# A change to a kernel

A Trainium2 kernel in Tile. Each change is traced through the code before it is run; then its result is given, and at the end why.

## The inputs

From the reference program:

~~~python
kernel_name = 'mk_conv_attn_hybrid_d2_conv_nchw128_096a44'
~~~

The reference program's inputs, by name, type and shape:

~~~text
x: float32 [32, 128, 56, 56]
L0_conv_dw_kernel: float32 [128, 1, 7, 7]
L0_conv_dw_bias: float32 [128]
L0_conv_ln_gamma: float32 [128]
L0_conv_ln_beta: float32 [128]
L0_conv_Wg: float32 [128, 8]
L0_conv_bg: float32 [8]
L0_conv_W1: float32 [8, 128, 512]
L0_conv_b1: float32 [8, 512]
L0_conv_W2: float32 [8, 512, 128]
L0_conv_b2: float32 [8, 128]
L0_conv_layer_scale: float32 [128, 1, 1]
L1_attn_w_qkv: float32 [128, 384]
L1_attn_b_qkv: float32 [384]
L1_attn_w_proj: float32 [128, 128]
L1_attn_b_proj: float32 [128]
L1_ffn_gate_w: float32 [64, 128]
L1_ffn_gate_b: float32 [64]
L1_ffn_weight1: float32 [64, 129, 512]
L1_ffn_weight2: float32 [64, 513, 128]
~~~

## The kernel

This version passes the check below. Parts that the changes do not touch are left out, as marked.

~~~python
from contextlib import ExitStack
import concourse.bass as bass
import concourse.tile as tile
from concourse import mybir
from concourse.masks import make_identity
from concourse._compat import with_exitstack
F32 = mybir.dt.float32
I32 = mybir.dt.int32
U32 = mybir.dt.uint32
AF = mybir.ActivationFunctionType
ALU = mybir.AluOpType
AX = mybir.AxisListType
PSUM = bass.MemoryType.PSUM
DRAM = bass.MemoryType.DRAM
P = 128
GJ = 7
GT = P * GJ
KS = 7
PAD = 3
@with_exitstack
def conv_attn_hybrid_kernel(
    ctx: ExitStack,
# ... lines 23 to 44 left out
):
    nc = tc.nc
    N, C, H, W = x.shape
    HW = H * W
    T = N * HW
    E = Wg.shape[1]
    FF = W1.shape[2]
    NF = FF // P
    CAP = int(1.25 * T / E)
    RW = C + 1 + E
    GR = 16
    NSET = E * (E + 1) // 2
    NONE = -(-(T + NSET * (GR - 1)) // GR) * GR
    ROWS = NONE + GR
    SB = 4
    NH = 8
    HD = C // NH
# ... lines 62 to 64 left out
    NK = N // 2
    NG = T // GT
    GPP = 2 * HW // GT
    TC = T // P
    assert C == P and N % 2 == 0 and (2 * HW) % GT == 0 and CAP % GR == 0 and E == 8
    assert T < 2**24 and ROWS < 2**24
    dram = ctx.enter_context(tc.tile_pool(name="dram", bufs=1, space=DRAM))
    conv_d = dram.tile([N, C, HW], F32, name="conv_d")
    t_d = dram.tile([T, C], F32, name="t_d")
    xb_d = dram.tile([ROWS, RW], F32, name="xb_d")
    t2_d = dram.tile([N, C, HW], F32, name="t2_d")
    mk_d = dram.tile([N, E2, HW], F32, name="mk_d")
    al_d = dram.tile([T], F32, name="al_d")
    fo_d = dram.tile([N, E2, C], F32, name="fo_d")
    band_d = dram.tile([C, KS * 2 * H], F32, name="band_d")
    const = ctx.enter_context(tc.tile_pool(name="const", bufs=1))
    ident = const.tile([P, P], F32, name="ident")
    make_identity(nc, ident)
    ones = const.tile([P, P], F32, name="ones")
    nc.vector.memset(ones, 1.0)
    turn = const.tile([C, C], F32, name="turn")
# ... lines 86 to 92 left out
    most = const.tile([C, 1], F32, name="most")
# ... lines 94 to 98 left out
    eps = const.tile([P, 2], F32, name="eps")
    nc.vector.memset(eps[:, 0:1], 1e-6)
    nc.vector.memset(eps[:, 1:2], 1e-5)
    def group_rows(d, g):
        return d[g * GT : (g + 1) * GT, :].rearrange("(j p) c -> p j c", p=P)
    def over(t, n):
        return t.unsqueeze(2).to_broadcast([t.shape[0], t.shape[1], n])
    def across(t, n):
        return t.unsqueeze(1).to_broadcast([t.shape[0], n, t.shape[1]])
    def segments(gl):
        got, t0 = [], gl * GT
        while t0 < (gl + 1) * GT:
            im = t0 // HW
            n = min((gl + 1) * GT, (im + 1) * HW) - t0
            got.append((im, t0 - im * HW, t0 - gl * GT, n))
            t0 += n
        return got
    def by_tile(t):
        return t.rearrange("c (j p) -> c j p", p=P)
    def inverse(pool, ss, e, name, bufs, r):
        st = pool.tile([P, 3, GJ], F32, name=name, bufs=bufs)
        v, y, a = (st[:, i, :] for i in range(3))
        nc.scalar.activation(v, ss, AF.Identity, bias=eps[:, e : e + 1], scale=1.0 / C)
        nc.scalar.activation(y, v, AF.Ln)
        nc.scalar.activation(y, y, AF.Exp, scale=-0.5)
        yield
        nc.gpsimd.tensor_tensor(a, v, y, ALU.mult)
        nc.gpsimd.tensor_tensor(a, a, y, ALU.mult)
        nc.gpsimd.tensor_scalar(a, a, -0.5, 1.5, ALU.mult, ALU.add)
        nc.gpsimd.tensor_tensor(r, y, a, ALU.mult)
        yield
    class InOrder:
        def __init__(self, engine):
            self.engine, self.last = engine, None
        def __getattr__(self, name):
            def issue(*a, **k):
                r = getattr(self.engine, name)(*a, **k)
                if self.last is not None:
                    tc.add_manual_dep(
                        r.ins, self.last,
                        mybir.DependencyInfo(
                            mybir.DependencyClass.NoSync, mybir.DependencyReason.DATA
                        ),
                        reason="order of the text",
                    )
                self.last = r.ins.name
                return r
            return issue
    def run(steps):
        for _ in steps:
            pass
    def in_turn(works):
        works, going = iter(works), []
        while True:
            new = next(works, None)
            if new is not None:
                going.append(new)
            if not going:
                return
            going = [w for w in going if next(w, run) is not run]
    WP = W + 2 * PAD
    HP = P // 2
    NB = N // 2
    WH, CH = W // 2, C // 2
    NE, NO = (KS + 1) // 2, KS // 2
    BL = (KS - 1) * 2 * H + H
    HH, QP = H // 2, P // 4
    assert H <= HP and N % 2 == 0 and W % 2 == 0 and NB * (WH + 1) * 4 <= 2048
    assert H % 2 == 0 and HH <= QP
    with tc.tile_pool(name="cv_c", bufs=1) as cc, tc.tile_pool(
        name="cv", bufs=3
    ) as cv, tc.tile_pool(name="cv_p", bufs=8, space=PSUM) as cvp:
        wt = cc.tile([C, KS, KS], F32, name="wt")
        nc.sync.dma_start(wt.rearrange("c a b -> c (a b)"), dw_kernel.rearrange("c o a b -> c (o a b)"))
        gp = cc.tile([C, KS, 2 * H], F32, name="gp")
# ... lines 174 to 177 left out
        bias = cc.tile([P, C], F32, name="bias")
        nc.sync.dma_start(bias, dw_bias.partition_broadcast(P))
        nbuf = 3
        bands = [cc.tile([P, KS, 2 * H], F32, name=f"band{i}") for i in range(nbuf)]
        turned_bands = [cc.tile([P, KS + NO, 2, QP], F32, name=f"br{i}") for i in range(nbuf)]
        xins = [cc.tile([P, N, WP], F32, name=f"xin{i}") for i in range(nbuf)]
# ... lines 184 to 188 left out
        def products(c, part):
            bt, xi, xs = turned_bands[c % nbuf], xins[c % nbuf], sums_of_x[c]
            wide = WH + (part == 1)
            pss = [cvp.tile([P, NB, wide], F32, name="cps") for r in range(2)]
# ... lines 193 to 212 left out
        for c in range(CH):
# ... lines 214 to 232 left out
            xs = sums_of_x[c] = cv.tile([P, N, WP // 2], F32, name="xs")
# ... lines 234 to 237 left out
            ot = cv.tile([P, NB, 2, W], F32, name="ot", bufs=3)
            for r in range(2):
                cr = r * CH + c
                ea = cv.tile([P, NB, WH], F32, name="ea", bufs=4)
# ... lines 242 to 263 left out
    RO = C + C + E
    CHUNKS = ((0, 4), (4, GJ))
    chosen = ExitStack()
    ch = chosen.enter_context(tc.tile_pool(name="ch", bufs=1))
    rst = ch.tile([P, TC], F32, name="rst")
    lgs = ch.tile([P, TC, E], F32, name="lgs")
    share = ch.tile([P, TC], F32, name="share")
    negl = ch.tile([P, TC], F32, name="negl")
    kept = ch.tile([P, TC, E], F32, name="kept")
    NQ = 4
    NGR = CAP // GR + E
    NBIG = NGR // P
    NREST = NQ * (NGR - NBIG * P)
    NBLK = NBIG - (-NREST // P)
    assert NREST % 16 == 0
    pi = ch.tile([P, E, NBLK], I32, name="pi")
    code = ch.tile([P, E, E], F32, name="code")
    nc.gpsimd.memset(code, -1.0)
    upper = ch.tile([P, E, E], F32, name="upper")
# ... lines 283 to 288 left out
    base = ch.tile([P, E, E], F32, name="base")
    FQ = GR - 1
    FW = E
    assert FQ * FW <= P
    fill = ch.tile([P, E * E // FW], I32, name="fill")
    lane = ch.tile([P, 2], I32, name="lane")
# ... lines 295 to 297 left out
    lanef = ch.tile([P, 2], F32, name="lanef")
    nc.vector.tensor_copy(lanef, lane)
    count = ch.tile([P, P // E], F32, name="count")
    for i in range(P // E):
        nc.gpsimd.memset(count[:, i : i + 1], float(i))
    own = ch.tile([P, E], F32, name="own")
    nc.vector.tensor_scalar(own, count[:, :E], lanef[:, 0:1], None, ALU.is_equal)
    place = ch.tile([P, P // E], F32, name="place")
    nc.vector.tensor_scalar(place, count, lanef[:, 1:2], None, ALU.is_equal)
    bet = ch.tile([C, 1], F32, name="bet")
    rw = ch.tile([C, RO], F32, name="rw")
    cb = ch.tile([P, C + E], F32, name="cb")
    pairs = ExitStack()
    pa_ = pairs.enter_context(tc.tile_pool(name="pairs", bufs=1))
    HALF = 2.0**23
    key = pa_.tile([P, E, TC], F32, name="key")
    less = pa_.tile([P, 1], F32, name="less")
    nc.vector.memset(less, -HALF)
    first_of = pa_.tile([P, E], F32, name="first_of")
    for e in range(E):
        nc.gpsimd.memset(first_of[:, e : e + 1], float(E - e))
    with tc.tile_pool(name="rt_c", bufs=1) as cc, tc.tile_pool(
        name="rt", bufs=6
    ) as rt, tc.tile_pool(name="rt_p", bufs=8, space=PSUM) as rtp:
# ... lines 322 to 324 left out
        gam = cc.tile([C, 1], F32, name="gam")
        nc.sync.dma_start(gam, ln_gamma.unsqueeze(1))
        nc.sync.dma_start(bet, ln_beta.unsqueeze(1))
        wg = cc.tile([C, E], F32, name="wg")
        nc.sync.dma_start(wg, Wg)
        bgt = cc.tile([P, E], F32, name="bgt")
        nc.sync.dma_start(bgt, bg.partition_broadcast(P))
        jm = cc.tile([C, C], F32, name="jm")
        nc.vector.tensor_scalar(jm, ident, 1.0 / C, None, ALU.subtract)
        raw = cc.tile([C, RO], F32, name="raw")
# ... lines 335 to 337 left out
        ps = rtp.tile([P, RO], F32, name="pa", tag="pc")
# ... lines 339 to 342 left out
        ps = rtp.tile([P, RO], F32, name="pa", tag="pc")
        nc.tensor.matmul(ps, jm, raw, start=True, stop=True)
        nc.vector.tensor_copy(rw, ps)
        CE = C + E
        jl = cc.tile([C, CE], F32, name="jl")
        nc.vector.tensor_copy(jl[:, :C], jm)
        nc.vector.tensor_copy(jl[:, C:], rw[:, C + C :])
        TB, UT = 3, 4 * GJ
        NC_, NU = -(-TC // TB), TC // UT
        assert TB * CE <= 512 and NU * UT == TC
        pe, ve, ac, gp = (InOrder(e) for e in (nc.tensor, nc.vector, nc.scalar, nc.gpsimd))
        ss = cc.tile([P, TC], F32, name="ss")
# ... lines 355 to 357 left out
        def load(g):
            pr, gl = divmod(g, GPP)
            ct = cts[g] = rt.tile([C, GT], F32, name="ct")
            for im, px, col, n in segments(gl):
                nc.sync.dma_start(ct[:, col : col + n], conv_d[2 * pr + im, :, px : px + n])
        def tiles_of(c):
            return range(c * TB, min((c + 1) * TB, TC))
        def centre(c):
            ps = banks[c] = rtp.tile([P, TB, CE], F32, name="pc")
            for i, t in enumerate(tiles_of(c)):
                g, j = divmod(t, GJ)
                pe.matmul(
                    ps[:, i, :], by_tile(cts[g])[:, j, :], jl, start=True, stop=True
                )
        def squares(c):
            ps, ts = banks[c], tiles_of(c)
            if c % 2 == 0 and len(ts) == TB:
                sq = sqs[c] = rt.tile([P, TB, C], F32, name="sqs", bufs=3)
                ac.activation(sq, ps[:, :, :C], AF.Square)
                return
            for i, t in enumerate(ts):
                sq = rt.tile([P, C], F32, name="sq", bufs=2)
                ac.activation(sq, ps[:, i, :C], AF.Square, accum_out=ss[:, t : t + 1])
        def raws(c):
            ps, ts = banks.pop(c), tiles_of(c)
            ve.tensor_copy(lgs[:, ts.start : ts.stop, :], ps[:, : len(ts), C:])
            if c in sqs:
                ve.tensor_reduce(
                    ss[:, ts.start : ts.stop], sqs.pop(c), AX.X, ALU.add
                )
        def cols(u):
            return slice(u * UT, (u + 1) * UT)
        def unit(u, name, shape=None):
            if (u, name) not in per:
                per[u, name] = rt.tile(shape or [P, UT], F32, name=name)
            return per[u, name]
        def inverse_root(u):
            v, y = unit(u, "v"), unit(u, "y")
            ac.activation(v, ss[:, cols(u)], AF.Identity, bias=eps[:, 0:1], scale=1.0 / C)
            ac.activation(y, v, AF.Ln)
            ac.activation(y, y, AF.Exp, scale=-0.5)
        def scaled(u):
            v, y, r, lg = unit(u, "v"), unit(u, "y"), rst[:, cols(u)], lgs[:, cols(u), :]
            gp.tensor_tensor(v, v, y, ALU.mult)
            gp.tensor_tensor(v, v, y, ALU.mult)
            gp.tensor_scalar(v, v, -0.5, 1.5, ALU.mult, ALU.add)
            gp.tensor_tensor(r, y, v, ALU.mult)
            gp.tensor_tensor(lg, lg, over(r, E), ALU.mult)
            gp.tensor_tensor(lg, lg, across(cb[:, C:], UT), ALU.add)
        def same(out, a, b):
            ve.tensor_tensor(out, a, over(b, E), ALU.is_equal)
        def ranked(w):
            gp.tensor_tensor(w, w, across(first_of, UT), ALU.mult)
        def first_marks(u):
            lg = lgs[:, cols(u), :]
            ve.tensor_reduce(unit(u, "m0"), lg, AX.X, ALU.max)
            same(unit(u, "w0", u3), lg, unit(u, "m0"))
        def first_ranks(u):
            ranked(unit(u, "w0"))
        def first_one(u):
            ve.tensor_reduce(unit(u, "i0"), unit(u, "w0"), AX.X, ALU.max)
            same(unit(u, "w0"), unit(u, "w0"), unit(u, "i0"))
        def others(u):
            rest = unit(u, "rest", u3)
            ve.scalar_tensor_tensor(
                rest, unit(u, "w0"), -3.0e38, lgs[:, cols(u), :], ALU.mult, ALU.add
            )
            ve.tensor_reduce(unit(u, "m1"), rest, AX.X, ALU.max)
        def second_marks(u):
            same(unit(u, "rest"), unit(u, "rest"), unit(u, "m1"))
        def second_ranks(u):
            ranked(unit(u, "rest"))
        def second_one(u):
            ve.tensor_reduce(unit(u, "i1"), unit(u, "rest"), AX.X, ALU.max)
            same(unit(u, "rest"), unit(u, "rest"), unit(u, "i1"))
        def both_ones(u):
            gp.tensor_tensor(unit(u, "rest"), unit(u, "rest"), unit(u, "w0"), ALU.add)
            gp.tensor_tensor(unit(u, "m1"), unit(u, "m1"), unit(u, "m0"), ALU.subtract)
        def shares_first(u):
            ac.activation(unit(u, "m1"), unit(u, "m1"), AF.Exp)
            ac.activation(negl[:, cols(u)], unit(u, "m0"), AF.Copy, scale=-1.0)
        def shares(u):
            m, p, sh_ = unit(u, "m1"), unit(u, "i0"), share[:, cols(u)]
            ve.tensor_scalar(m, m, 1.0, None, ALU.add)
            ve.reciprocal(sh_, m)
            ve.tensor_scalar(p, sh_, 0.5, 1.0, ALU.max, ALU.min)
            ve.tensor_scalar(p, p, 2.0 * HALF, None, ALU.mult)
        def keyed(u):
            w = unit(u, "rest")
            gp.tensor_tensor(w, w, over(unit(u, "i0"), E), ALU.mult)
        def key_kept(u):
            ac.activation(
                key[:, :, cols(u)], unit(u, "rest").rearrange("p t e -> p e t"),
                AF.Identity, bias=less,
            )
            for k in [k for k in per if k[0] == u]:
                del per[k]
# ... lines 455 to 476 left out
    with tc.tile_pool(name="sel", bufs=1) as se, tc.tile_pool(
        name="sel2", bufs=2
    ) as s2, tc.tile_pool(name="sel_p", bufs=2, space=PSUM) as sep:
        def total(cnt):
            ps = sep.tile([P, E], F32, name="tot")
            nc.tensor.matmul(ps, ones, cnt, start=True, stop=True)
            return ps
        pe, ve, ac, gp = (InOrder(e) for e in (nc.tensor, nc.vector, nc.scalar, nc.gpsimd))
        EH = E // 4
        thr = se.tile([P, E], F32, name="thr")
        halves = thr.rearrange("p (k h i) -> p h k i", k=2, h=2)
        more = se.tile([P, 2, EH], F32, name="more")
        nc.vector.memset(more[:, 0], 0.0)
        nc.vector.memset(more[:, 1], float(CAP) / P)
        junk = [se.tile([P, TC], F32, name=f"junk{i}") for i in range(2)]
        cut, under, tots = {}, {}, {}
        for h in range(2):
            cut[h] = s2.tile([P, 2, EH], F32, name=f"cut{h}")
            nc.vector.memset(cut[h], 2.0**23 - 0.5)
        def counts(b, h):
            cnt = s2.tile([P, 2, EH], F32, name=f"cnt{h}")
            ps = tots[h] = sep.tile([P, 2, EH], F32, name="tot")
# ... lines 499 to 502 left out
            under[h] = s2.tile([P, 2, EH], F32, name=f"under{h}")
# ... lines 504 to 519 left out
        def taken(b, h):
            up = s2.tile([P, 2, EH], F32, name=f"up{h}")
            ve.tensor_scalar(up, tots.pop(h), float(T - CAP), 2.0 ** (24 - b), ALU.is_le, ALU.mult)
            cut[h] = halves[:, h] if b == 24 else s2.tile([P, 2, EH], F32, name=f"cut{h}")
            gp.tensor_tensor(cut[h], up, under.pop(h), ALU.add)
# ... lines 525 to 528 left out
        later = se.tile([P, P], F32, name="later")
# ... lines 530 to 534 left out
        ones_c = se.tile([P, TC], F32, name="ones_c")
        nc.gpsimd.memset(ones_c, 1.0)
        one = se.tile([P, 1], F32, name="one")
        nc.gpsimd.memset(one, 1.0)
        negt = se.tile([P, E], F32, name="negt")
        nc.vector.tensor_scalar(negt, thr, -1.0, None, ALU.mult)
        ngt = se.tile([P, E], F32, name="ngt")
        eqs = []
        for e in range(E):
            k = key[:, e, :]
            eq = se.tile([P, TC], F32, name=f"eq{e}")
# ... lines 546 to 559 left out
        lack = se.tile([P, E], F32, name="lack")
        nc.vector.tensor_scalar(lack, total(ngt), float(-CAP), None, ALU.add)
        HC = TC // 2
        def ranks(src, add, name):
            pa = sep.tile([P, 2, 512], F32, name="col", bufs=1)
            pb = sep.tile([P, 2, 512], F32, name="aft", bufs=2)
# ... lines 566 to 569 left out
            run_ = s2.tile([P, TC], F32, name="run")
# ... lines 571 to 576 left out
            out = s2.tile([P, TC], F32, name=name)
# ... lines 578 to 587 left out
        S = E * E
        JB = P // E
        assert TC % JB == 0
        ps = sep.tile([P, JB, E], F32, name="gram", tag="tot")
# ... lines 592 to 596 left out
        sized = se.tile([P, JB, E], F32, name="sized")
        nc.vector.tensor_tensor(sized, ps, over(place, E), ALU.mult)
        part = se.tile([P, E], F32, name="part")
        nc.vector.tensor_reduce(part, sized.rearrange("p j e -> p e j"), AX.X, ALU.add)
        spread = se.tile([P, E, E], F32, name="spread")
        nc.vector.tensor_tensor(spread, over(own, E), across(part, E), ALU.mult)
        ps = sep.tile([P, E, E], F32, name="sizes", tag="tot")
        nc.tensor.matmul(ps, ones, spread, start=True, stop=True)
        size = se.tile([P, E, E], F32, name="size")
        nc.vector.tensor_copy(size, ps)
        def diagonal(t):
            return t.rearrange("p a b -> p (a b)")[:, :: E + 1]
        alone = se.tile([P, E], F32, name="alone")
# ... lines 610 to 614 left out
        ni = se.tile([P, E, E], I32, name="ni")
        nc.vector.tensor_scalar(ni, size, float(GR - 1), None, ALU.add)
        nc.vector.tensor_scalar(ni, ni, 4, None, ALU.logical_shift_right)
        num = se.tile([P, E, E], F32, name="num")
        nc.vector.tensor_copy(num, ni)
        gran = se.tile([P, E, E], F32, name="gran")
# ... lines 621 to 624 left out
        allg = se.tile([P, 1], F32, name="allg")
# ... lines 626 to 631 left out
        def either(t, name):
            two = se.tile([P, E, E], F32, name=name)
            nc.vector.tensor_tensor(two, t, t.rearrange("p a b -> p b a"), ALU.add)
            nc.vector.tensor_copy(diagonal(two), diagonal(t))
            return two
        both, lie = either(num, "both"), either(gran, "lie")
        firsts = se.tile([P, E, E + 1], F32, name="firsts")
# ... lines 639 to 642 left out
        steps = se.tile([P, E, E], F32, name="steps")
        nc.vector.tensor_copy(steps[:, :, 0:1], lie[:, :, 0:1])
        nc.vector.tensor_tensor(steps[:, :, 1:], lie[:, :, 1:], lie[:, :, : E - 1], ALU.subtract)
        order = se.tile([P, NBLK], I32, name="order")
        nc.gpsimd.iota(order, pattern=[[P, NBLK]], base=0, channel_multiplier=1)
        part_ = se.tile([P, 2, NBLK - NBIG], I32, name="part_")
# ... lines 649 to 652 left out
        odd = se.tile([P, NBLK - NBIG], F32, name="odd")
        nc.vector.tensor_copy(odd, part_[:, 1])
        nth = se.tile([P, NBLK], F32, name="nth")
# ... lines 656 to 658 left out
        far = se.tile(b4, F32, name="far")
# ... lines 660 to 665 left out
        ptr = se.tile([P, E, NBLK], F32, name="ptr")
        nc.vector.tensor_reduce(ptr, far, AX.X, ALU.add)
        nc.vector.tensor_tensor(ptr, ptr, nthb, ALU.add)
        has = se.tile([P, E, NBLK], F32, name="has")
# ... lines 670 to 679 left out
        def by_fill(t):
            return t.rearrange("p (i r) b -> p i (r b)", i=S // FW).unsqueeze(2).to_broadcast(f4)
        nc.vector.tensor_tensor(size, base, size, ALU.add)
        nc.vector.scalar_tensor_tensor(num, num, float(GR), base, ALU.mult, ALU.add)
        till = se.tile(f4, F32, name="till")
# ... lines 685 to 688 left out
        within = se.tile(f4, F32, name="within")
        nc.vector.tensor_tensor(within, till, by_fill(num), ALU.is_lt)
        nc.vector.tensor_tensor(till, till, within, ALU.mult)
        ps = sep.tile([P, S // FW], F32, name="ends", tag="tot")
# ... lines 693 to 699 left out
    with tc.tile_pool(name="sc_c", bufs=1) as cc, tc.tile_pool(
        name="sc", bufs=4
    ) as sc, tc.tile_pool(name="sc_p", bufs=2, space=PSUM) as scp:
        tok0 = cc.tile([P, GJ], I32, name="tok0")
        nc.gpsimd.iota(tok0, pattern=[[P, GJ]], base=0, channel_multiplier=1)
        tokf = cc.tile([P, GJ], F32, name="tokf")
        nc.vector.tensor_copy(tokf, tok0)
        before = cc.tile([P, P], F32, name="before")
# ... lines 708 to 712 left out
        power = cc.tile([P, E], F32, name="power")
        for e in range(E):
            nc.vector.memset(power[:, e : e + 1], float(2**e))
        nil = cc.tile([P, RW], F32, name="nil")
        nc.vector.memset(nil, 0.0)
        past = cc.tile([P, 1], F32, name="past")
# ... lines 719 to 722 left out
        S = E * E
        so_far = sc.tile([P, GJ + 1, S], F32, name="so_far")
        nc.vector.memset(so_far[:, GJ, :], 0.0)
        nc.vector.tensor_copy(so_far[0:1, GJ, :], base[0:1].rearrange("p a b -> p (a b)"))
        XS = 6
        outs_ = [cc.tile([P, GJ, 2, RW], F32, name=f"xs{i}") for i in range(XS)]
        adds = [cc.tile([P, GJ, 2, C], F32, name=f"add{i}") for i in range(3)]
        for ad in adds:
            nc.vector.tensor_copy(ad[:, :, 0, :], across(cb[:, :C], GJ))
        def to_rows(d, idx, row):
            s = nc.gpsimd.indirect_dma_start(
                out=xb_d,
                out_offset=bass.IndirectOffsetOnAxis(ap=idx, axis=0),
                in_=row,
                in_offset=None,
                bounds_check=ROWS - 1,
                oob_is_err=False,
            )
            if d:
                tc.declare_no_dep(s.ins, group="rows", reason="no two tokens have one row")
            tc.add_to_no_dep_group("rows", s.ins)
# ... lines 744 to 746 left out
        def load(g):
            pr, gl = divmod(g, GPP)
            ct = cts[g] = sc.tile([C, GT], F32, name="ct", bufs=5)
            xg = xgs[g] = sc.tile([C, GT], F32, name="xg", bufs=5)
            for im, px, col, n in segments(gl):
                nc.sync.dma_start(
                    xg[:, col : col + n],
                    x[2 * pr + im].rearrange("c h w -> c (h w)")[:, px : px + n],
                )
                nc.sync.dma_start(ct[:, col : col + n], conv_d[2 * pr + im, :, px : px + n])
        def sets(g):
            nonlocal so_far
            bits = sc.tile(e3, F32, name="bits", bufs=2)
# ... lines 760 to 762 left out
            mask = sc.tile([P, GJ], F32, name="mask", bufs=2)
            ve.tensor_reduce(mask, bits, AX.X, ALU.add)
            of = ofs[g] = sc.tile([P, GJ, S], F32, name="of")
# ... lines 766 to 768 left out
            was, so_far = so_far, sc.tile([P, GJ + 1, S], F32, name="so_far")
# ... lines 770 to 773 left out
        def ranks(g):
            ps = nexts[g] = scp.tile([P, GJ, S], F32, name="ps")
            pe.matmul(ps, before, ofs[g], start=True, stop=False)
            pe.matmul(ps, ones, counts.pop(g)[:, :GJ, :], start=False, stop=True)
        def places(g):
            of = ofs.pop(g)
            ve.tensor_tensor(of, of, nexts.pop(g), ALU.mult)
            at_ = sc.tile([P, GJ], F32, name="at", bufs=2)
            ve.tensor_reduce(at_, of, AX.X, ALU.add)
            rds[g] = sc.tile([P, GJ], I32, name="rd", bufs=8)
            ve.tensor_scalar(rds[g], at_, float(ROWS), None, ALU.add)
        def add_beta(g):
            ac.activation(xgs[g], xgs[g], AF.Identity, bias=bet)
        def turn_x(g):
            xg, ad = xgs.pop(g), adds[g % 3]
            for j0, j1 in CHUNKS:
                ps = scp.tile([P, 4, C], F32, name="px", bufs=3)
                for j in range(j0, j1):
                    pe.matmul(ps[:, j - j0, :], by_tile(xg)[:, j, :], turn, start=True, stop=True)
                ac.copy(ad[:, j0:j1, 1, :], ps[:, : j1 - j0, :])
        def rows(g):
            cols = slice(g * GJ, (g + 1) * GJ)
            xs, ct = outs_[g % XS], cts.pop(g)
            gates = sc.tile(e3, F32, name="gates", bufs=2)
# ... lines 798 to 802 left out
            for j in range(GJ):
                ps = scp.tile([P, 2, C], F32, name="pa", bufs=3)
# ... lines 805 to 814 left out
            ve.tensor_scalar(
                xs[:, :, 0, C].bitcast(I32), tokf, float(g * GT), None, ALU.add
            )
        def send(g):
            rd, xs = rds.pop(g), outs_[g % XS]
            for j in range(GJ):
                to_rows(g or j, rd[:, j : j + 1], xs[:, j, 0, :])
            ac.dma_start(group_rows(t_d, g), xs[:, :, 1, :C])
        for k in range(-1, NG + 4):
            for back, what in (
                (-1, load), (0, sets), (1, ranks), (1, add_beta), (4, send), (3, rows),
                (2, places), (2, turn_x),
            ):
                if 0 <= k - back < NG:
                    what(k - back)
        for i in range(fill.shape[1]):
            to_rows(1, fill[: FQ * FW, i : i + 1], nil[: FQ * FW])
    with tc.tile_pool(name="ex_w", bufs=2) as ew, tc.tile_pool(
        name="ex", bufs=3
    ) as exp, tc.tile_pool(name="ex_p", bufs=2, space=PSUM) as exps:
        lsq = ew.tile([C, C], F32, name="lsq", bufs=1)
        lst = ew.tile([C, 1], F32, name="lst", bufs=1)
        nc.sync.dma_start(lst, layer_scale.rearrange("c a b -> c (a b)"))
        nc.vector.tensor_scalar(lsq, turn, lst, None, ALU.mult)
        def turned(src, dst):
            n = src.shape[1]
            ps = exps.tile([P, NF, P], F32, name="p_w", bufs=1)
            for f in range(n):
                pe.transpose(ps[:, f, :], src[:, f, :], ident)
            sT = ew.tile([C, NF, P], F32, name="wT")
            nc.scalar.copy(sT[:, :n, :], ps[:, :n, :])
            yield
            ps = exps.tile([P, NF, C], F32, name="p_w", bufs=1)
            for f in range(n):
                pe.matmul(ps[:, f, :], sT[:, f, :], lsq, start=True, stop=True)
            nc.scalar.copy(dst, ps[:, :n, :])
            yield
        def gather(e, b):
            rows, n = (P, GR) if b < NBIG else (min(P, NREST - (b - NBIG) * P), GR // NQ)
            xs = exp.tile([P, GR, RW], F32, name="xe", bufs=5)
            gp.indirect_dma_start(
                out=xs[:rows, :n].rearrange("p r c -> p (r c)"),
                out_offset=None,
                in_=xb_d.rearrange("(g r) c -> g (r c)", r=n),
                in_offset=bass.IndirectOffsetOnAxis(ap=pi[:rows, e, b : b + 1], axis=0),
            )
            return xs, rows, n
        AHEAD = 3
        pe, gp = InOrder(nc.tensor), InOrder(nc.gpsimd)
        blocks = [(e, b) for e in range(E) for b in range(NBLK)]
        blocks = blocks[NBIG:NBLK] + blocks[:NBIG] + blocks[NBLK:]
        got, weights = {}, {}
        xTs, hTs = {}, {}
        def fetched(k):
            if k < len(blocks) and k not in got:
                got[k] = gather(*blocks[k])
        def expert(e):
            w1 = ew.tile([C, FF], F32, name="w1")
            nc.sync.dma_start(w1, W1[e])
            w2r = ew.tile([P, NF, C], F32, name="w2r")
            nc.sync.dma_start(w2r, W2[e].rearrange("(f p) c -> p f c", p=P))
            b1t = ew.tile([P, NF], F32, name="b1t")
            with nc.allow_non_contiguous_dma(reason="512 biases"):
                nc.sync.dma_start(b1t, b1[e].rearrange("(f p) -> p f", p=P))
            b2r = ew.tile([P, 1, C], F32, name="b2r")
            nc.sync.dma_start(b2r[:, 0, :], b2[e].partition_broadcast(P))
            weights[e] = [w1, b1t, w2r, b2r]
        def expert_turned(e):
            w1, b1t, w2r, b2r = weights[e]
            w2 = ew.tile([P, NF, C], F32, name="w2")
            b2t = ew.tile([P, 1, C], F32, name="b2t")
            weights[e] = w1, b1t, w2, b2t[:, 0, :]
            yield from turned(w2r, w2)
            yield from turned(b2r, b2t)
        steps = []
        for i, (e, b) in enumerate(blocks):
            n = GR if b < NBIG else GR // NQ
            steps += [(i, e, s0) for s0 in range(0, n, SB)]
        def rows_in(k):
            i, e, s0 = steps[k]
            xa, rows, n = got[i]
            pt = exps.tile([C, SB, P], F32, name="ept")
            for j in range(SB):
                pe.transpose(pt[:, j, :rows], xa[:rows, s0 + j, :C], ident[:rows, :rows])
            xT = xTs[k] = exp.tile([C, SB, P], F32, name="xeT")
            nc.vector.tensor_copy(xT[:, :, :rows], pt[:, :, :rows])
        def hidden(k):
            i, e, s0 = steps[k]
            rows, xT, (w1, b1t) = got[i][1], xTs.pop(k), weights[e][:2]
            hT = hTs[k] = exp.tile([P, NF, SB, P], F32, name="hT")
            for f in range(NF):
                ph = exps.tile([P, SB, P], F32, name="ph", bufs=3)
                pe.matmul(
                    ph[:, :, :rows], w1[:, f * P : (f + 1) * P], xT[:, :, :rows],
                    start=True, stop=True,
                )
                nc.scalar.activation(
                    hT[:, f, :, :rows], ph[:, :, :rows], AF.Gelu, bias=b1t[:, f : f + 1]
                )
        def rows_out(k):
            i, e, s0 = steps[k]
            (xa, rows, n), hT, (w2, b2t) = got[i], hTs.pop(k), weights[e][2:]
            xs = xa[:, s0 : s0 + SB]
            py = exps.tile([P, SB, C], F32, name="py")
            for j in range(SB):
                for f in range(NF):
                    pe.matmul(
                        py[:rows, j, :], hT[:, f, j, :rows], w2[:, f, :],
                        start=(f == 0), stop=(f == NF - 1),
                    )
            ys = exp.tile([P, SB, C], F32, name="ys", bufs=10)
            nc.vector.tensor_tensor(ys[:rows], py[:rows], across(b2t, SB)[:rows], ALU.add)
            nc.vector.tensor_tensor(
                ys[:rows], ys[:rows],
                xs[:rows, :, C + 1 + e : C + 2 + e].to_broadcast([rows, SB, C]), ALU.mult,
            )
            for j in range(SB):
                s = gp.indirect_dma_start(
                    out=t_d,
                    out_offset=bass.IndirectOffsetOnAxis(ap=xs[:rows, j, C : C + 1].bitcast(I32), axis=0),
                    in_=ys[:rows, j, :],
                    in_offset=None,
                    bounds_check=T - 1,
                    oob_is_err=False,
                    compute_op=ALU.add,
                )
                if i % NBLK or s0 or j:
                    tc.declare_no_dep(s.ins, group=f"add{e}", reason="no token comes twice")
                tc.add_to_no_dep_group(f"add{e}", s.ins)
        expert(0)
        run(expert_turned(0))
        turning = iter(())
        for i in range(AHEAD):
            fetched(i)
        for k in range(-2, len(steps)):
            if k >= 0 and steps[k][2] == 0:
                fetched(steps[k][0] + AHEAD)
                if steps[k][0] % NBLK == 0 and steps[k][1] + 1 < E:
                    expert(steps[k][1] + 1)
            if k + 2 < len(steps):
                rows_in(k + 2)
            if 0 <= k + 1 < len(steps):
                hidden(k + 1)
            if k >= 0:
                rows_out(k)
            if k >= 0 and k + 6 < len(steps) and steps[k + 6][1] != steps[k + 5][1]:
                turning = expert_turned(steps[k + 6][1])
            next(turning, None)
    chosen.close()
    keep = ctx.enter_context(tc.tile_pool(name="keep", bufs=1))
    pT = keep.tile([C, E2, N], F32, name="pT")
    NT = NG * GJ
    FAR = -3.0e38
    Q = 4
    NS = E2 // Q
    assert N * Q == P and 2 * NS <= 2 * E2
    largest = ExitStack()
    big = largest.enter_context(tc.tile_pool(name="big", bufs=1))
    fw1s, fw2s = {}, {}
    def fetch(i):
        e = slice(i * Q, (i + 1) * Q)
        fw1s[i] = big.tile([C, Q, FF2], F32, name="fw1", tag="s", bufs=5)
        nc.sync.dma_start(fw1s[i], weight1[e, :C, :].rearrange("e c f -> c e f"))
        fw2s[i] = big.tile([P, Q, NF2, C], F32, name="fw2", tag="ev", bufs=3)
        nc.sync.dma_start(fw2s[i], weight2[e, :FF2, :].rearrange("e (p f) o -> p e f o", f=NF2))
    with tc.tile_pool(name="at_c", bufs=1) as cc, tc.tile_pool(
        name="at", bufs=2
    ) as at, tc.tile_pool(name="at_p", bufs=2, space=PSUM) as atp:
        tc.keep_in_program_order(
            nc.scalar.preload_act_table_set("natural_log_exp_and_others")
        )
        def bank(name):
            return atp.tile([P, 4, P], F32, name=name, tag="tp", bufs=3)
        wr = at.tile([C, 3 * C], F32, name="wr", tag="lg", bufs=1)
        nc.sync.dma_start(wr, w_qkv)
        ps = bank("p_w")[:, :3, :].rearrange("p a c -> p (a c)")
        nc.tensor.matmul(ps, turn, wr, start=True, stop=True)
        wq = cc.tile([C, 3 * C], F32, name="wq")
        nc.vector.tensor_copy(wq, ps)
        nc.sync.dma_start(wq[C - 1 : C, :], b_qkv.partition_broadcast(1))
        nc.vector.tensor_scalar(wq[:, :C], wq[:, :C], float(C) ** -0.5, None, ALU.mult)
        wpr = big.tile([C, C], F32, name="wpr", tag="s", bufs=5)
        nc.sync.dma_start(wpr, w_proj)
        ps = bank("p_w")
        nc.tensor.transpose(ps[:, 0, :], wpr, ident)
        wpT = big.tile([C, C], F32, name="wpT", tag="ev", bufs=3)
        nc.vector.tensor_copy(wpT, ps[:, 0, :])
        ps = bank("p_w")
        nc.tensor.matmul(ps[:, 0, :], wpT, turn, start=True, stop=True)
        wp = cc.tile([C, C], F32, name="wp")
        nc.vector.tensor_scalar(wp, ps[:, 0, :], -1.0, None, ALU.mult)
        bpr = cc.tile([C, 1], F32, name="bpr")
        nc.sync.dma_start(bpr, b_proj.unsqueeze(1))
        gw = at.tile([E2, C], F32, name="gw", tag="pb", bufs=1)
        nc.sync.dma_start(gw, gate_w)
        gb = cc.tile([2 * E2, 1], F32, name="gb")
        for im in range(2):
            nc.sync.dma_start(gb[im * E2 : (im + 1) * E2, :], gate_b.unsqueeze(1))
        ps = bank("p_w")
        nc.tensor.transpose(ps[:, 0, :E2], gw, ident[:E2, :E2])
        gwr = cc.tile([C, E2], F32, name="gwr")
        nc.vector.tensor_copy(gwr, ps[:, 0, :E2])
        ps = bank("p_w")
        nc.tensor.matmul(ps[:, 0, :E2], turn, gwr, start=True, stop=True)
        gwT = cc.tile([C, E2 + 1], F32, name="gwT")
        nc.vector.tensor_scalar(gwT[:, :E2], ps[:, 0, :E2], most, None, ALU.mult)
        nc.vector.tensor_tensor(gwT[:, E2 :], turn[:, C - 1 : C], ident[:, C - 1 : C], ALU.subtract)
        ps = bank("p_w")
        nc.tensor.matmul(ps[:, 0, 0:1], turn, bpr, start=True, stop=True)
        bp = cc.tile([C, 1], F32, name="bp")
        nc.vector.tensor_copy(bp, ps[:, 0, 0:1])
        zTs = [cc.tile([C, GJ, P], F32, name=f"zT{i}") for i in range(2)]
        ls = cc.tile([P, GJ, 2, E2], F32, name="ls")
        nc.vector.memset(ls, 0.0)
        for i in range(2):
            nc.vector.memset(zTs[i], 1.0)
        pe, ve, sc, gp = (InOrder(e) for e in (nc.tensor, nc.vector, nc.scalar, nc.gpsimd))
        def squares(src, ss):
            sq = at.tile([P, C], F32, name="sq", bufs=2)
            sc.activation(sq[:, : C - 1], src[:, : C - 1], AF.Square, accum_out=ss)
        BETWEEN = 4
        sums_of, roots_of = {}, {}
        def sums_at(g, leaves):
            q = g if leaves else g - BETWEEN
            if q not in sums_of:
                sums_of[q] = at.tile([P, 2, GJ], F32, name="ss")
            return sums_of[q][:, 1 if leaves else 0]
        def there(q):
            return slice(0 if q + BETWEEN < NG else 1, 2 if q >= 0 else 1)
        def root_first(q):
            st = roots_of[q] = at.tile([P, 4, 2, GJ], F32, name="st", bufs=12)
            of = there(q)
            v, y = st[:, 0, of], st[:, 1, of]
            sc.activation(
                v, sums_of.pop(q)[:, of], AF.Identity, bias=eps[:, 1:2], scale=1.0 / C
            )
            sc.activation(y, v, AF.Ln)
            sc.activation(y, y, AF.Exp, scale=-0.5)
        def root_step(q):
            st = roots_of.pop(q)
            v, y, a, r = (st[:, i, there(q)] for i in range(4))
            gp.tensor_tensor(a, v, y, ALU.mult)
            gp.tensor_tensor(a, a, y, ALU.mult)
            gp.tensor_scalar(a, a, -0.5, 1.5, ALU.mult, ALU.add)
            gp.tensor_tensor(r, y, a, ALU.mult)
            if q >= 0:
                us[q].append(st[:, 3, 1])
            if q + BETWEEN < NG:
                roots[q + BETWEEN] = st[:, 3, 0]
        sh = [P, HD, NH, HD]
        def heads(t):
            return t.rearrange("p (h i) -> p h i", i=HD)
        def over_queries(t):
            return heads(t).rearrange("p h j -> p j h").unsqueeze(3).to_broadcast(sh)
        def tile_parts(gl):
            got = []
            for im, px, col, n in segments(gl):
                c, end = col, col + n
                while c < end:
                    if c % P == 0 and end - c >= P:
                        k = (end - c) // P
                        got.append((im, c // P, c // P + k, slice(0, P)))
                        c += k * P
                    else:
                        k = min(end, (c // P + 1) * P) - c
                        got.append((im, c // P, c // P + 1, slice(c % P, c % P + k)))
                        c += k
            return got
        trs, zrs, roots, qs_, oTs, t2s, us, lgt = ({} for _ in range(8))
        kvs, pivot, ss_, evs, sms, rs = ({} for _ in range(6))
        def keys(n):
            kv = kvs[n] = atp.tile([P, 2, 2, C], F32, name="kv", bufs=3)
            for i in range(2):
                g, j = divmod(n + i, GJ)
                pe.matmul(
                    kv[:, i].rearrange("p a c -> p (a c)"), zTs[g % 2][:, j, :], wq[:, C:],
                    start=True, stop=True,
                )
        def ends(n):
            kx = kvs[n, "x"] = at.tile([P, 2, 2, NH], F32, name="kx", bufs=2)
            k4 = kvs[n][:, :, 0].rearrange("p n (h i) -> p n h i", i=HD)
            ve.tensor_reduce(kx[:, 0], k4, AX.X, ALU.max)
            ve.tensor_reduce(kx[:, 1], k4, AX.X, ALU.min)
        def pivots(n):
            kx = kvs.pop((n, "x"))
            c = pivot[n] = at.tile([P, 2, C], F32, name="c", bufs=2)
# ... lines 1101 to 1114 left out
        def offsets(n):
            s = ss_[n] = big.tile(sh, F32, name="s", bufs=5)
            kv = kvs[n - n % 2][:, n % 2]
            c = pivot[n - n % 2][:, n % 2]
            ve.tensor_tensor(
                s, over_queries(kv[:, 0]), heads(c).unsqueeze(1).to_broadcast(sh), ALU.subtract
            )
        def scores(n):
            g, j = divmod(n, GJ)
            s3 = ss_[n].rearrange("p j h i -> p j (h i)")
            gp.tensor_tensor(
                s3, s3, qs_[g][:, 1, j].unsqueeze(1).to_broadcast([P, HD, C]), ALU.mult
            )
        def exps(n):
            sc.activation(ss_[n], ss_[n], AF.Exp)
        def values(n):
            ev = evs[n] = big.tile(sh, F32, name="ev", bufs=3)
            kv = kvs[n - n % 2][:, n % 2]
            ve.tensor_tensor(ev, ss_[n], over_queries(kv[:, 1]), ALU.mult)
        def sums(t, out):
            for j in range(HD):
                pe.matmul(
                    out, t[:, j].rearrange("p h i -> p (h i)"), ident,
                    start=(j == 0), stop=(j == HD - 1), is_transpose=True,
                )
        def sums_s(n):
            if n % 2 == 0:
                sms[n] = atp.tile([C, 2, 2, P], F32, name="sm")
            sums(ss_.pop(n), sms[n - n % 2][:, n % 2, 0, :])
        def sums_ev(n):
            sums(evs.pop(n), sms[n - n % 2][:, n % 2, 1, :])
        def inverse_first(n):
            r = rs[n] = at.tile([C, 2, P], F32, name="r")
            sc.activation(r, sms[n][:, :, 0, :], AF.Ln)
            sc.activation(r, r, AF.Exp, scale=-1.0)
        def quotients(n):
# ... lines 1151 to 1155 left out
            for x, y in ((g, j), (g1, j1)):
                if y == 0:
                    oTs[x] = at.tile([C, GJ, P], F32, name="oT")
# ... lines 1159 to 1163 left out
        def load(g):
            tr = trs[g] = at.tile([P, GJ, C], F32, name="tr", bufs=5)
            nc.sync.dma_start(tr, group_rows(t_d, g))
        def head_squares(g, j0, j1):
            ss = sums_at(g, False)
            for j in range(j0, j1):
                squares(trs[g][:, j, :], ss[:, j : j + 1])
        def head_scale(g, j0, j1):
            if j0 == 0:
                zrs[g] = at.tile([P, GJ, C], F32, name="zr", bufs=1)
            for j in range(j0, j1):
                sc.activation(
                    zrs[g][:, j, :], trs[g][:, j, :], AF.Copy, scale=roots[g][:, j : j + 1]
                )
        held = {}
        def head_turn(g, j0, j1):
            ps = held["x", g, j0] = bank("p_x")
            for j in range(j0, j1):
                pe.transpose(ps[:, j - j0, :], zrs[g][:, j, :], ident)
        def head_turned(g, j0, j1):
            ps = held.pop(("x", g, j0))
            sc.copy(zTs[g % 2][: C - 1, j0:j1, :], ps[: C - 1, : j1 - j0, :])
        def head_query(g, j0, j1):
            ps = held["q", g, j0] = bank("p_q")
            for j in range(j0, j1):
                pe.matmul(
                    ps[:, j - j0, :], zTs[g % 2][:, j, :], wq[:, :C], start=True, stop=True
                )
        def head_queries(g, j0, j1):
            if j0 == 0:
                qs_[g] = at.tile([P, 2, GJ, C], F32, name="q")
            ps = held.pop(("q", g, j0))
            sc.copy(qs_[g][:, 1, j0:j1, :], ps[:, : j1 - j0, :])
            above = qs_[g][:, 0, j0:j1, :]
            sc.activation(above, ps[:, : j1 - j0, :], AF.Relu)
            sc.activation(above, above, AF.Sign)
        def tail_sum(g, j0, j1):
            ps = held["t", g, j0] = bank("pp")
            pe.matmul(
                ps[:, : j1 - j0, :], wp, oTs[g][:, j0:j1, :], start=True, stop=False,
                skip_group_check=True,
            )
            for j in range(j0, j1):
                pe.matmul(
                    ps[:, j - j0, :], trs[g][:, j, :], ident, start=False, stop=(j == j1 - 1),
                    is_transpose=True, skip_group_check=True,
                )
        def tail_summed(g, j0, j1):
            pr, gl = divmod(g, GPP)
            if j0 == 0:
                t2s[g] = at.tile([C, GT], F32, name="t2")
            t2, ps = t2s[g], held.pop(("t", g, j0))
            sc.activation(by_tile(t2)[:, j0:j1, :], ps[:, : j1 - j0, :], AF.Identity, bias=bp)
            if j1 == GJ:
                for im, px, col, n in segments(gl):
                    nc.sync.dma_start(t2_d[2 * pr + im, :, px : px + n], t2[:, col : col + n])
        def tail_row(g, j0, j1):
            ps = held["u", g, j0] = bank("p_u")
            for j in range(j0, j1):
                pe.transpose(ps[:, j - j0, :], by_tile(t2s[g])[:, j, :], ident)
        def tail_rows(g, j0, j1):
            if j0 == 0:
                us[g] = [at.tile([P, GJ, C], F32, name="u", bufs=9)]
            u, ss = us[g][0], sums_at(g, True)
            ps = held.pop(("u", g, j0))
            sc.copy(u[:, j0:j1, :], ps[:, : j1 - j0, :])
            for j in range(j0, j1):
                squares(ps[:, j - j0, :], ss[:, j : j + 1])
        def tail_logits(g):
            ps = held["l", g] = atp.tile([P, GJ, E2 + 1], F32, name="p_l", tag="tp", bufs=3)
            for j in range(GJ):
                pe.matmul(
                    ps[:, j, :], by_tile(t2s[g])[:, j, :], gwT, start=True, stop=True
                )
        def tail_scale(g, k0, k1):
            ps, r = held["l", g], us[g][1]
            for im, j0, j1, p in tile_parts(g % GPP):
                for j in range(max(j0, k0), min(j1, k1)):
                    sc.activation(
                        ls[p, j, im, :], ps[p, j, :E2], AF.Copy, scale=r[p, j : j + 1]
                    )
            if k1 == GJ:
                al = held["a", g] = at.tile([P, GJ], F32, name="al", bufs=2)
                sc.copy(al, ps[:, :, E2])
                del held["l", g]
        def tail_turn(g, j0, j1):
            ps = held["g", g, j0] = bank("p_g")
            for j in range(j0, j1):
                pe.transpose(
                    ps[:, j - j0, :], ls[:, j].rearrange("p a e -> p (a e)"), ident
                )
            if j1 == GJ:
                pe.transpose(ps[:GJ, 3, :], held.pop(("a", g)), ident)
        def tail_turned(g, j0, j1):
            pr, gl = divmod(g, GPP)
            if gl == 0 and j0 == 0:
                lgt[pr] = at.tile([2 * E2, HW], F32, name="lg", bufs=1)
# ... lines 1261 to 1270 left out
            if j1 == GJ:
                aT = at.tile([GJ, P], F32, name="aT", bufs=2)
# ... lines 1273 to 1276 left out
        def choose(pr):
            lg = lgt.pop(pr)
            m8 = at.tile([2 * E2, 8], F32, name="fm8")
            ve.max(m8, lg)
            sm = at.tile([2 * E2, 3], F32, name="fsm")
# ... lines 1282 to 1284 left out
            pb = at.tile([2 * E2, HW], F32, name="pb", bufs=1)
# ... lines 1286 to 1310 left out
            for part in parts:
# ... lines 1312 to 1317 left out
                ps = atp.tile([P, E2], F32, name="acc", tag="tp", bufs=3)
# ... lines 1319 to 1330 left out
        def part_turn(pb, part):
            im, gl, j0, j1, p, px = part
            e, pn = slice(im * E2, (im + 1) * E2), p.stop - p.start
            ps = atp.tile([P, GJ, E2], F32, name="cm", tag="tp", bufs=3)
            for j in range(j1 - j0):
                pe.transpose(
                    ps[:pn, j, :], pb[e, px + j * pn : px + (j + 1) * pn], ident[e, e]
                )
            return ps
        def part_turned(pr, ps, part, tag="mT", bufs=1):
            im, gl, j0, j1, p, px = part
            r, nj, pn = us[pr * GPP + gl][1], j1 - j0, p.stop - p.start
            mT = at.tile([P, GJ, E2], F32, name="mT", tag=tag, bufs=bufs)
            if p.start:
                sc.copy(mT[p, :nj], ps[:pn, :nj])
            for j in range(nj):
                sc.activation(
                    mT[p, j], mT[p, j] if p.start else ps[p, j], AF.Copy,
                    scale=r[p, j0 + j : j0 + j + 1],
                )
            return mT
        def part_sum(pr, ps, mT, part, first, last):
            im, gl, j0, j1, p, px = part
            u = us[pr * GPP + gl][0]
            for j in range(j1 - j0):
                pe.matmul(
                    ps, u[p, j0 + j, :], mT[p, j, :], start=first and j == 0,
                    stop=last and j == j1 - j0 - 1,
                )
        def in_turn_parts(pr, pb, parts):
            ahead = part_turn(pb, parts[0])
            for i, part in enumerate(parts):
                im, px = part[0], part[-1]
                if px == 0:
                    ps = atp.tile([P, E2], F32, name="acc", tag="kv", bufs=3)
# ... lines 1366 to 1392 left out
        ROOT = 32
        CHOICE = 50
# ... lines 1395 to 1406 left out
        def group_work(place):
            for what, of in work.pop(place, ()):
                what(*of)
            if place in choices:
                choosing.append(choose(choices.pop(place)))
            if choosing and next(choosing[0], run) is run:
                choosing.pop(0)
        def tile_work(k, back, what, every=1):
            n = k - back
            if 0 <= n < NT and n % every == 0:
                what(n)
# ... lines 1418 to 1436 left out
    with tc.tile_pool(name="f_c", bufs=1) as cc, tc.tile_pool(
        name="f", bufs=2
    ) as fp, tc.tile_pool(name="f_p", bufs=1, space=PSUM) as fps, tc.tile_pool(
        name="o", bufs=2
    ) as op:
        hb = cc.tile([P, NF2, E2], F32, name="hb")
        rows = cc.tile([E2, FF2], F32, name="hbr")
        nc.sync.dma_start(rows, weight1[:, C, :])
        ps = fps.tile([P, NF2, E2], F32, name="p_hb", tag="p_t", bufs=2)
# ... lines 1446 to 1448 left out
        ob = cc.tile([P, NS, C], F32, name="ob")
# ... lines 1450 to 1454 left out
        outF = cc.tile([E2 + 1, N, C], F32, name="outF")
        nc.vector.memset(outF[E2 : E2 + 1, :, : C - 1], -root / (1.0 - root))
        nc.vector.memset(outF[E2 : E2 + 1, :, C - 1 :], 1.0)
        back = cc.tile([C, C], F32, name="back")
        nc.vector.tensor_scalar(back, turn, most, None, ALU.mult)
        pTb = cc.tile([C, E2, N], F32, name="pTb")
        EB = 512 // N
        for i in range(0, E2, EB):
            ps = fps.tile([P, EB, N], F32, name="p_b", tag="p_t", bufs=2)
            nc.tensor.matmul(ps, back, pT[:, i : i + EB, :], start=True, stop=True)
            nc.vector.tensor_copy(pTb[:, i : i + EB, :], ps)
        so = cc.tile([P, NS, C], F32, name="so")
        for i in range(NS):
# ... lines 1468 to 1470 left out
            ph = fps.tile([P, FF2], F32, name="p_fh", bufs=2)
# ... lines 1472 to 1476 left out
            h = fp.tile([P, FF2], F32, name="fh")
            nc.scalar.copy(h, ph)
            pt = fps.tile([P, NF2, P], F32, name="p_ft", tag="p_t", bufs=2)
            for f in range(NF2):
                nc.tensor.transpose(pt[:, f, :], h[:, f::NF2], ident)
            hT = fp.tile([P, NF2, P], F32, name="fhT")
# ... lines 1483 to 1489 left out
            po = fps.tile([P, C], F32, name="p_fo", bufs=1)
# ... lines 1491 to 1505 left out
        OC = 448
        for n in range(N):
            mk = op.tile([E2 + 1, HW], F32, name="mk")
            nc.sync.dma_start(mk[:E2], mk_d[n])
            nc.sync.dma_start(mk[E2 : E2 + 1], al_d[n * HW : (n + 1) * HW].unsqueeze(0))
            t2 = op.tile([C, HW], F32, name="to")
            nc.sync.dma_start(t2, t2_d[n])
            ot = op.tile([C, HW], F32, name="oo", bufs=2)
            for c0 in range(0, HW, OC):
                ps = fps.tile([C, OC], F32, name="p_o", bufs=3)
# ... lines 1516 to 1519 left out
_INS = [
# ... lines 1521 to 1525 left out
def kernel(**inputs):
# ... lines 1527 to 1533 left out
    for name in _INS:
        a = _np.ascontiguousarray(inputs[name])
        arrays[f"in_{name}_dram"] = a
        args.append(nc.dram_tensor(f"in_{name}_dram", a.shape, _mybir.dt.from_np(a.dtype), kind="ExternalInput").ap())
    shape = arrays["in_x_dram"].shape
    args.append(nc.dram_tensor("out_0_dram", shape, _mybir.dt.float32, kind="ExternalOutput").ap())
# ... lines 1540 to 1544 left out
~~~

## The check

Each version is built for the chip and then run in the instruction-level simulator with its race detector on. The run must end, and the outputs must be finite and agree with the reference within bounds. A version can fail by a data race, a semaphore race, a deadlock, NaN or inf, wrong values, a read of memory that it has not written, or a refusal by the build. The simulator fills memory that was never written with NaN and refuses most reads of bytes that still belong to an earlier tile. Tile gives a tile its slot at its first write; tiles of one tag take their slots in the order in which the code first writes them, while other ready work may be reordered; a deadlock over slots is found when the kernel is built.

## Change 1, to the kernel above

~~~diff
--- before.py
+++ after.py
@@ -942,8 +942,7 @@
                     tc.declare_no_dep(s.ins, group=f"add{e}", reason="no token comes twice")
                 tc.add_to_no_dep_group(f"add{e}", s.ins)
         expert(0)
-        run(expert_turned(0))
-        turning = iter(())
+        turning = expert_turned(0)
         for i in range(AHEAD):
             fetched(i)
         for k in range(-2, len(steps)):
@@ -956,6 +955,8 @@
             if 0 <= k + 1 < len(steps):
                 hidden(k + 1)
             if k >= 0:
+                if k == 0:
+                    run(turning)
                 rows_out(k)
             if k >= 0 and k + 6 < len(steps) and steps[k + 6][1] != steps[k + 5][1]:
                 turning = expert_turned(steps[k + 6][1])
~~~

### Trace

1. The diff, hunk by hunk.
- Hunk 1: `run(expert_turned(0))` and `turning = iter(())` become `turning = expert_turned(0)`. This touches the creation point of `w2`, `b2t`, `wT` (pool `ew`, bufs=2) and `p_w` (PSUM, bufs=1).
- Hunk 2: at `k == 0`, `run(turning)` is placed before `rows_out(k)`. No shape, tag or index changes.

2. Where does the generator now run? Its body has four yields: two in `turned(w2r, w2)` and two in `turned(b2r, b2t)`. The printed `next(turning, None)` ends every trip.
- k=-2: `rows_in(0)`, then phase 1: four transposes of `w2r` into `p_w`, and a copy to `wT`.
- k=-1: `rows_in(1)`, `hidden(0)`, then phase 2: four matmuls with `lsq`, and a copy into `w2`.
- k=0: `fetched`, `expert(1)`, `rows_in(2)`, `hidden(1)`, then `run(turning)`: phase 3 (transpose of `b2r`), phase 4 (copy into `b2t`), end. Then `rows_out(0)`.
- After that, `next(turning, None)` on the finished generator returns None.

3. Does any reader meet `weights[0]` in its wrong form? `expert(0)` stores the list `[w1, b1t, w2r, b2r]`. The first `next`, at k=-2, replaces it by `w1, b1t, w2, b2t[:, 0, :]`. `hidden(0)` at k=-1 takes `[:2]`, which is `w1, b1t` in both forms. `rows_out(0)` takes `[2:]` at k=0, two trips after the replacement, so it names the turned tiles. Closed.

4. Are the bytes of `w2` and `b2t` written in program order before their first read? `nc.scalar.copy(dst, ps[:, :n, :])` covers all NF=4 blocks of `w2` at k=-1 and the one block of `b2t` in `run(turning)`. The first reads are `w2[:, f, :]` and `across(b2t, SB)` in `rows_out(0)`, later in the text of the same trip. Tile traces the read after write from that order and makes the semaphore. Had `run` followed `rows_out`, `b2t` would be unwritten; it does not.

5. Slots of `ew`. At k=0 `expert(1)` is called before phases 3 and 4 of expert 0. Does it take `b2r` from under them? With bufs=2, expert 0 and expert 1 hold one slot each of `w1`, `w2r`, `b1t`, `b2r`. `expert(2)` comes when block NBLK's first step is reached, after expert 0's turning has ended. `wT` is first written in order: `w2r` part, `b2r` part; each is released by its own matmuls. No third live tile arises.

6. `p_w` with one buffer and `pe` in text order: can this lock? PE order is now ept(0), transposes to `p_w`, ept(1), `ph` matmuls of `hidden(0)`, `lsq` matmuls to `p_w`, ept(2), `hidden(1)`, the `b2r` transpose and matmul, then `py`. The second `p_w` needs the scalar copy of the first, which depends only on earlier PE work. The four `ph` tiles on 3 buffers wait for Gelu, which waits for the earlier matmul and an `hT` slot; `hT` has 3 and only two are live before `rows_out(0)`. `xeT` has three slots for `rows_in` 0, 1, 2; `rows_in(2)` takes the third. `ept` has 2, drained by the vector copy. Every wait points backward in text, so no cycle closes.

7. PSUM collisions and accumulation. `p_w` is 4·128·4 = 2048 bytes, one bank; with ept 2, ph 3, py 2 the pool stays at 8 banks. The new neighbours on PE write other tiles, hence other banks. Each `p_w` matmul has `start=True, stop=True` on its own columns. The Trainium skill's PSUM page says a `first_mm` clears bits, not data, over the bank; nothing accumulates across these columns, so the values stand.

8. Later experts. `steps[k+6][1] != steps[k+5][1]` selects k+6 as the next expert's first step. Could it overwrite `turning` before expert 0's generator has ended? The assignment is in trips with k>=0 and follows `run(turning)`, so the old generator is exhausted. `if k == 0` never meets another generator.

9. Operands and values: `lsq` is written before `expert(0)`, and each turning instruction is the same as earlier in form, engine and memory. The gathers and `no_dep` groups keep their order and arguments.

10. Weighing: no fault was met. The riskiest new access is the read of `b2t` in `rows_out(0)`, since only two of four phases run through `next`; `run(turning)` directly before it closes this. The forecast is a pass.

Verdict before the run: it passes the check (chance of passing: 96 in 100).

### Result

The version passed the check. It also gave the right result on a Trainium2 chip.

## Why change 1 passed

A near version read memory that it had not written, or went out of bounds:

~~~text
RuntimeError: Attempt to read data for sbuf tensor b2t_23349 (id: 2448) accessed memory that's potentially conflicting with
  - key_7968 (line 313, id: 297)
  - xs1_12822 (line 728, id: 1421)
~~~

From that version to this one:

~~~diff
--- before.py
+++ after.py
@@ -956,4 +956,6 @@
                 hidden(k + 1)
             if k >= 0:
+                if k == 0:
+                    run(turning)
                 rows_out(k)
             if k >= 0 and k + 6 < len(steps) and steps[k + 6][1] != steps[k + 5][1]:
~~~

The place that could most easily break is the bias read in `rows_out(0)`: `ys[:rows], py[:rows], across(b2t, SB)[:rows]`. `expert_turned(0)` swaps `b2t` into `weights[0]` at its first `next`, but writes that tile only in its fourth phase. The printed `next(turning, None)` gives one phase at k=-2 (transposes of `w2r`) and one at k=-1 (`w2` written). Phases three and four, which turn `b2r` and copy it into `b2t`, remain when k=0 begins. `run(turning)` under `if k == 0` drains them before `rows_out(k)`, so the copy precedes the add in the text and Tile orders the pair.

The near version lacks those two lines. There `rows_out(0)` comes before the third phase, and `b2t` is read with no write ahead of it. Its message says so: a read of `b2t_23349` met bytes still belonging to `key_7968` and `xs1_12822`, tiles of earlier pools. The message does not print the reading instruction; the add in `rows_out(0)` is likely. `w2` is not named, which fits its write at k=-1. In the original kernel `run(expert_turned(0))` before the loop protected the read. The deciding rule, refusal of bytes that still belong to an earlier tile, comes from the stated check and the message. This version also gave the right result on the chip.

The trace in hindsight. The forecast was right. Step 4 decided it, with the phase count of step 2: two phases by `next`, two by `run(turning)`, then the read. Step 4's remark that `b2t` would be unwritten had `run` followed `rows_out` is borne out by the near run, in which the drain is absent altogether. Recounted: `p_w` is 4·128·4 = 2048 bytes, one bank, and 1 + 2 + 3 + 2 gives 8 banks; two `hT` tiles are live before `rows_out(0)`. The pass settles the slot question of step 5 and the deadlock question of step 6 for this build. No step rested on left-out lines.

To carry over. When a generator that was run to its end is instead stepped inside a pipelined loop, count its yields against the trips before the first consumer, and check that whatever is left, above all the last tile it writes, is drained before that read.
